# A change to a kernel

A Trainium2 kernel in Tile for eight cores. Each change is traced through the code before it is run; then its result is given, and at the end why.

## The inputs

From the reference program:

~~~python
kernel_name = 'mk_sandwich_d1_jaxref_r8_2bfc5d'
~~~

The reference program's inputs, by name, type and shape, before any split over the cores:

~~~text
L0_attn_x: bfloat16 [8, 512, 128]
L0_attn_wq: bfloat16 [1, 128, 128]
L0_attn_wk: bfloat16 [1, 128, 128]
L0_attn_wv: bfloat16 [1, 128, 128]
L0_attn_wo: bfloat16 [1, 128, 128]
L0_ffn_g1: bfloat16 [128]
L0_ffn_g2: bfloat16 [128]
L0_ffn_w_down: bfloat16 [128, 64]
L0_ffn_wq: bfloat16 [64, 64]
L0_ffn_wk: bfloat16 [64, 64]
L0_ffn_wv: bfloat16 [64, 64]
L0_ffn_w_up: bfloat16 [64, 128]
L0_ffn_router_w: bfloat16 [128, 8]
L0_ffn_w1: bfloat16 [8, 128, 256]
L0_ffn_w2: bfloat16 [8, 256, 128]
L0_ffn_w3: bfloat16 [8, 128, 256]
~~~

## The kernel

This version passes the check below.

~~~python
import numpy as np
import ml_dtypes
from concourse import mybir
F32 = mybir.dt.float32
F16 = mybir.dt.float16
BF = mybir.dt.bfloat16
AF = mybir.ActivationFunctionType
ALU = mybir.AluOpType
AX = mybir.AxisListType
EPS = 1e-5
def input_shard_spec():
    return {"L0_attn_x": (("core_a", "core_b", "hbm"), None, None)}
def _tables():
    f32 = np.float32
    pos = np.arange(512, dtype=f32)
    fr = np.power(f32(10000.0), -np.arange(64, dtype=f32) / f32(64)).astype(f32)
    ang = (pos[None, :] * fr[:, None]).astype(f32)
    c, s = np.cos(ang), np.sin(ang)
    m = f32(128.0 ** -0.5)
    ropeA = np.stack([np.concatenate([c, c], 0) * m, np.concatenate([-s, s], 0) * m], 1)
    inv = (f32(1.0) / np.power(f32(10000.0), np.arange(0, 4, 2, dtype=f32) / f32(4))).astype(f32)
    a2 = (pos[None, :] * inv[:, None]).astype(f32)
    ropeB = np.zeros((128, 2, 512), f32)
    for f in range(2):
        ropeB[:64, f] = np.cos(a2[f])[None]
        ropeB[64:, f] = np.sin(a2[f])[None]
    ropeB *= f32(0.5 ** 0.5)
    ident = np.eye(128, dtype=f32)
    i = np.arange(128)
    h = i % 64
    j64 = np.arange(64)
    r = i % 32
    I2 = (h[:, None] == j64[None, :]).astype(f32)
    maskA = np.where(i[None, :] <= i[:, None], 0.0, -1e30)
    maskR = np.where(j64[None, :] <= h[:, None], 0.0, -1e30)
    maskE = np.where(j64[None, :] >= h[:, None], 0.0, -1e30)
    cols = np.zeros((128, 10), f32)
    for s in range(2):
        cols[:, s] = ((r < 24) & ((r % 8) // 4 == s)) | (r == 24 + s)
        cols[:, 2 + s] = i // 64 == s
    cols[:, 4] = -1.0 * ((r >= 8) & (r < 16))
    cols[:, 5] = -1.0 * ((r >= 16) & (r < 24)) + ((r == 24) | (r == 25))
    cols[:, 6] = (r == 24) | (r == 25)
    cols[:, 7] = EPS
    cols[:, 8] = EPS * EPS
    cols[:, 9] = np.e
    sel8 = np.zeros((128, 8, 128), f32)
    for e in range(8):
        sel8[e, e, :] = 1.0
    c16 = np.concatenate([ident, I2, ropeA.reshape(128, -1)], 1).astype(np.float16)
    cb = np.concatenate([maskA, maskR, maskE], 1).astype(ml_dtypes.bfloat16)
    c32 = np.concatenate([cols, ident, ropeB.reshape(128, -1)], 1).astype(f32)
    return c16, cb, c32, sel8[:8].reshape(8, -1).astype(np.float16)
def kernel(tc, ins, outs):
    nc = tc.nc
    out = outs[0]
    c16n, cbn, c32n, sel8n = [np.ascontiguousarray(a) for a in _tables()]
    c16d = nc.inline_tensor(c16n, name="c16tab")
    cbd = nc.inline_tensor(cbn, name="cbtab")
    c32d = nc.inline_tensor(c32n, name="c32tab")
    sel8d = nc.inline_tensor(sel8n, name="sel8tab")
    x = ins["L0_attn_x"]
    with (
        tc.sbuf_pool(name="sb", bufs=1) as sb,
        tc.sbuf_pool(name="wk", bufs=3) as wk,
        tc.psum_pool(name="ps", bufs=1) as ps,
    ):
        def S(shape, dt, name):
            return sb.tile(shape, dt, name=name)
        def W(shape, dt, name):
            return wk.tile(shape, dt, name=name)
        def rs():
            return ps.tile([128, 512], F32, name="rs", tag="rs", bufs=3)
        def es():
            return ps.tile([128, 512], F32, name="es", tag="es", bufs=3)
        def mm(shape, dt=F32):
            return ps.tile(shape, dt, name="mt", tag="mt", bufs=2)
        nc.scalar.preload_act_table_set("natural_log_exp_and_others")
        x_sb = S([128, 4, 128], BF, "x_sb")
        c16 = S([128, c16n.shape[1]], F16, "c16")
        c32 = S([128, c32n.shape[1]], F32, "c32")
        cb = S([128, 256], BF, "cb")
        sel8 = S([8, 8, 128], F16, "sel8")
        wA = S([128, 4, 128], BF, "wA")
        wAs = S([128, 2, 128], BF, "wAs")
        wB = S([128, 2, 64], BF, "wB")
        wv = S([64, 64], BF, "wv")
        wd = S([128, 2, 64], BF, "wd")
        gb = S([128, 2], BF, "gb")
        wup = S([64, 128], BF, "wup")
        rw = S([128, 8], BF, "rw")
        w1 = S([128, 8, 256], BF, "w1")
        w3 = S([128, 8, 256], BF, "w3")
        w2 = S([128, 8, 2, 128], BF, "w2")
        nc.sync.dma_start(out=x_sb[:], in_=x[0].rearrange("(t p) d -> p t d", p=128))
        nc.scalar.dma_start(out=c32[:, 0:138], in_=c32d[:, 0:138])
        nc.sync.dma_start(out=c16[:], in_=c16d[:, :])
        nc.scalar.dma_start(out=wA[:, 0, :], in_=ins["L0_attn_wq"][0])
        nc.sync.dma_start(out=wA[:, 1, :], in_=ins["L0_attn_wk"][0])
        nc.scalar.dma_start(out=wA[:, 2, :], in_=ins["L0_attn_wv"][0])
        nc.sync.dma_start(out=wA[:, 3, :], in_=ins["L0_attn_wo"][0])
        nc.sync.dma_start(out=cb[:], in_=cbd[:, :])
        nc.sync.dma_start(out=gb[:, 0:1], in_=ins["L0_ffn_g1"].rearrange("(p o) -> p o", o=1))
        nc.sync.dma_start(out=wd[:, 0, :], in_=ins["L0_ffn_w_down"][:, :])
        nc.gpsimd.dma_start(out=c32[:, 138:], in_=c32d[:, 138:])
        for n, nm in enumerate(("L0_ffn_wq", "L0_ffn_wk")):
            nc.gpsimd.dma_start(out=wB[0:64, n, :], in_=ins[nm][:, :])
            nc.gpsimd.dma_start(out=wB[64:128, n, :], in_=ins[nm][:, :])
        nc.sync.dma_start(out=wv[:], in_=ins["L0_ffn_wv"][:, :])
        nc.sync.dma_start(out=wup[:], in_=ins["L0_ffn_w_up"][:, :])
        nc.sync.dma_start(out=gb[:, 1:2], in_=ins["L0_ffn_g2"].rearrange("(p o) -> p o", o=1))
        nc.sync.dma_start(out=rw[:], in_=ins["L0_ffn_router_w"][:, :])
        nc.sync.dma_start(out=sel8[:], in_=sel8d[:, :].rearrange("p (e j) -> p e j", e=8))
        nc.sync.dma_start(out=w1[:], in_=ins["L0_ffn_w1"].rearrange("e d f -> d e f"))
        nc.sync.dma_start(out=w3[:], in_=ins["L0_ffn_w3"].rearrange("e d f -> d e f"))
        nc.sync.dma_start(out=w2[:], in_=ins["L0_ffn_w2"].rearrange("e (c f) d -> f e c d", f=128))
        id16 = c16[:, 0:128]
        I2 = c16[:, 128:192]
        ropeA = c16[:, 192:1216].rearrange("p (k t) -> p k t", k=2)
        slotm = c32[:, 0:2]
        halfm = c32[:, 2:4]
        lomq, lomk, onesk = c32[:, 4:5], c32[:, 5:6], c32[:, 6:7]
        epsb, eps2b = c32[:, 7:8], c32[:, 8:9]
        id32 = c32[:, 10:138]
        ropeB = c32[:, 138:1162].rearrange("p (f t) -> p f t", f=2)
        maskA, maskR, maskE = cb[:, 0:128], cb[:, 128:192], cb[:, 192:256]
        WB = S([128, 2, 16, 4, 8], F16, "WB")
        tw = S([128, 2, 32, 4], F16, "tw")
        NM = S([128, 4, 2, 2, 128], F16, "NM")
        vp = S([128, 8, 8, 10], F16, "vp")
        zero = S([128, 256], BF, "zero")
        nc.gpsimd.memset(WB[:], 0.0)
        nc.gpsimd.memset(tw[:], 0.0)
        nc.gpsimd.memset(NM[:], 0.0)
        nc.gpsimd.memset(vp[:], 0.0)
        nc.gpsimd.memset(vp[0:64, :, :, 4:5], 1.0)
        nc.gpsimd.memset(vp[64:128, :, :, 9:10], 1.0)
        nc.gpsimd.memset(zero[:], 0.0)
        g32 = S([128, 2], F32, "g32")
        def rsqrt(dst, src, n, scale=1.0, bias=None):
            l = W([128, n], F32, "lnv")
            nc.scalar.activation(l[:], src, AF.Ln, bias=bias if bias is not None else epsb, scale=scale)
            nc.scalar.activation(dst, l[:], AF.Exp, scale=-0.5)
        stA = S([128, 4, 6], F32, "stA")
        mvA = S([128, 4, 2], F32, "mvA")
        rA = S([128, 4], F32, "rA")
        hA = S([128, 4, 128], F16, "hA")
        hAT = S([128, 512], F16, "hAT")
        for t in range(4):
            nc.vector.bn_stats(stA[:, t, :], x_sb[:, t, :])
            nc.vector.bn_aggr(mvA[:, t, :], stA[:, t, :])
        rsqrt(rA[:], mvA[:, :, 1], 4)
        pt = mm([128, 4, 128], F16)
        for t in range(4):
            nc.vector.tensor_scalar(hA[:, t, :], x_sb[:, t, :], mvA[:, t, 0:1], rA[:, t:t + 1], op0=ALU.subtract, op1=ALU.mult)
            nc.tensor.transpose(pt[:, t, :], hA[:, t, :], id16)
        nc.vector.tensor_copy(wAs[:, :, 0:64], wA[:, 0:2, 64:128])
        nc.vector.tensor_copy(wAs[:, :, 64:128], wA[:, 0:2, 0:64])
        nc.scalar.copy(hAT[:, 0:256], pt[:, 0:2, :].rearrange("p a b -> p (a b)"))
        nc.scalar.copy(hAT[:, 256:512], pt[:, 2:4, :].rearrange("p a b -> p (a b)"))
        pw = mm([128, 128])
        wvT = S([128, 128], BF, "wvT")
        nc.tensor.matmul(pw[:], lhsT=wA[:, 2, :], rhs=id16, start=True, stop=True)
        nc.scalar.copy(wvT[:], pw[:])
        pw2 = mm([128, 128])
        wvo = S([128, 128], F16, "wvo")
        wst = S([128, 6], F32, "wst")
        wmv = S([128, 2], F32, "wmv")
        nc.tensor.matmul(pw2[:], lhsT=wvT[:], rhs=wA[:, 3, :], start=True, stop=True)
        nc.vector.bn_stats(wst[:], pw2[:])
        nc.vector.bn_aggr(wmv[:], wst[:])
        nc.vector.tensor_scalar(wvo[:], pw2[:], wmv[:, 0:1], None, op0=ALU.subtract)
        qkr = S([128, 2, 512], F16, "qkr")
        vA = S([128, 4, 128], F16, "vA")
        for hf in range(2):
            cols = slice(256 * hf, 256 * hf + 256)
            for n in (1, 0):
                p = es()
                for k, w in enumerate((wA, wAs)):
                    nc.tensor.matmul(p[:, 256 * k:256 * k + 256], lhsT=w[:, n, :], rhs=hAT[:, cols], start=True, stop=True)
                tt = W([128, 2, 256], F16, "ropet")
                nc.vector.tensor_tensor(tt[:], p[:].rearrange("p (k t) -> p k t", k=2), ropeA[:, :, cols], ALU.mult)
                nc.vector.tensor_tensor(qkr[:, n, cols], tt[:, 0, :], tt[:, 1, :], ALU.add)
        pv = mm([128, 4, 128])
        for t in range(4):
            nc.tensor.matmul(pv[:, t, :], lhsT=hAT[:, 128 * t:128 * t + 128], rhs=wvo[:], start=True, stop=True)
        nc.scalar.copy(vA[:], pv[:])
        nc.gpsimd.tensor_copy(wd[:, 1, :], wd[:, 0, :])
        nc.gpsimd.tensor_copy(g32[:], gb[:])
        for f in range(2):
            src = wB[:].rearrange("p n (h d) -> p (n h) d", d=4)
            nc.gpsimd.tensor_copy(tw[0:64, f, :, 2 * f:2 * f + 2], src[0:64, :, 2 * f:2 * f + 2])
            nc.gpsimd.tensor_scalar_mul(tw[64:128, f, :, 2 * f:2 * f + 1], src[64:128, :, 2 * f + 1:2 * f + 2], -1.0)
            nc.gpsimd.tensor_copy(tw[64:128, f, :, 2 * f + 1:2 * f + 2], src[64:128, :, 2 * f:2 * f + 1])
            nc.gpsimd.tensor_copy(WB[:, f, :, 0:3, :], tw[:, f].rearrange("p (a s) d -> p a (s d)", s=2).unsqueeze(2).to_broadcast([128, 16, 3, 8]))
        x1 = S([128, 4, 128], F32, "x1")
        z = S([128, 4, 128], F32, "z")
        smA = S([128, 4], F32, "smA")
        es2 = S([128, 4], F32, "es2")
        rr = S([128, 4], F32, "rr")
        PA = [None] * 4
        TA = (3, 2, 1, 0)
        for t in TA:
            N = 128 * (t + 1)
            s = rs()
            nc.tensor.matmul(s[:, :N], lhsT=qkr[:, 0, 128 * t:128 * t + 128], rhs=qkr[:, 1, 0:N], start=True, stop=False)
            nc.tensor.matmul(s[:, N - 128:N], lhsT=id16, rhs=maskA, start=False, stop=True)
            nm = W([128, 1], F32, "nmA")
            nc.vector.tensor_reduce(nm[:], s[:, :N], axis=AX.X, op=ALU.max, negate=True)
            PA[t] = S([128, N], F16, f"PA{t}")
            nc.scalar.activation(PA[t][:], s[:, :N], AF.Exp, bias=nm[:], accum_out=smA[:, t:t + 1])
        rps = {}
        for t in TA:
            N = 128 * (t + 1)
            pT = mm([128, 512], F16)
            for j in range(t + 1):
                nc.tensor.transpose(pT[:, 128 * j:128 * j + 128], PA[t][:, 128 * j:128 * j + 128], id16)
            PTa = W([128, 512], F16, "PTa")
            nc.vector.tensor_copy(PTa[:, :N], pT[:, :N])
            r = es() if t else rs()
            rps[t] = r
            for j in range(t + 1):
                nc.tensor.matmul(r[:, 0:128], lhsT=PTa[:, 128 * j:128 * j + 128], rhs=vA[:, j, :], start=(j == 0), stop=(j == t))
            st = W([128, 6], F32, "st")
            mv = W([128, 2], F32, "mv")
            nc.vector.bn_stats(st[:], r[:, 0:128])
            nc.vector.bn_aggr(mv[:], st[:])
            nc.vector.tensor_scalar(es2[:, t:t + 1], smA[:, t:t + 1], EPS, smA[:, t:t + 1], op0=ALU.mult, op1=ALU.mult)
            rsqrt(rr[:, t:t + 1], mv[:, 1:2], 1, bias=es2[:, t:t + 1])
            nc.vector.scalar_tensor_tensor(x1[:, t, :], r[:, 0:128], rr[:, t:t + 1], x_sb[:, t, :], op0=ALU.mult, op1=ALU.add)
        stB = S([128, 4, 6], F32, "stB")
        mvB = S([128, 4, 2], F32, "mvB")
        rz = S([128, 4], F32, "rz")
        rh = S([128, 4], F32, "rh")
        hB = S([128, 4, 128], F16, "hB")
        hT = S([128, 512], F16, "hBT")
        for t in TA:
            nc.vector.bn_stats(stB[:, t, :], x1[:, t, :])
            nc.vector.bn_aggr(mvB[:, t, :], stB[:, t, :])
        rsqrt(rh[:], mvB[:, :, 1], 4, scale=1.0 + EPS, bias=eps2b)
        rsqrt(rz[:], mvB[:, :, 1], 4)
        pt = mm([128, 4, 128], F16)
        for t in range(4):
            nc.vector.tensor_scalar(hB[:, t, :], x1[:, t, :], mvB[:, t, 0:1], rh[:, t:t + 1], op0=ALU.subtract, op1=ALU.mult)
            nc.tensor.transpose(pt[:, t, :], hB[:, t, :], id16)
        nc.scalar.activation(hT[:], pt[:].rearrange("p a b -> p (a b)"), AF.Copy, scale=g32[:, 0:1])
        for t in range(4):
            nc.gpsimd.tensor_scalar(z[:, t, :], x1[:, t, :], mvB[:, t, 0:1], rz[:, t:t + 1], op0=ALU.subtract, op1=ALU.mult)
        pc = mm([128, 512])
        nc.tensor.matmul(pc[:], lhsT=wd[:].rearrange("p a b -> p (a b)"), rhs=hT[:], start=True, stop=True)
        cs = S([128, 2, 512], F16, "cs")
        for f in range(2):
            nc.vector.tensor_tensor(cs[:, f, :], pc[:], ropeB[:, f, :], ALU.mult)
        cv = S([64, 512], F16, "cv")
        nc.scalar.copy(cv[:], pc[0:64, :])
        qf = S([128, 2, 512], F16, "qf")
        kf = S([128, 2, 512], F16, "kf")
        qm = S([128, 2, 8, 2, 64], F16, "qm")
        km = S([128, 2, 8, 2, 64], F16, "km")
        for T in range(2):
            for n in (1, 0):
                p = es() if n else rs()
                for f in range(2):
                    nc.tensor.matmul(p[:], lhsT=WB[:, f, 8 * n + 4 * T:8 * n + 4 * T + 4].rearrange("p g r c -> p (g r c)"), rhs=cs[:, f, :], start=(f == 0), stop=(f == 1))
                hi = W([128, 512], F16, "hi")
                if n:
                    nc.scalar.activation(hi[:], p[:], AF.Identity, bias=onesk)
                    nc.vector.scalar_tensor_tensor(kf[:, T, :], hi[:], lomk, p[:], op0=ALU.mult, op1=ALU.add)
                else:
                    nc.scalar.copy(hi[:], p[:])
                    nc.vector.scalar_tensor_tensor(qf[:, T, :], hi[:], lomq, p[:], op0=ALU.mult, op1=ALU.add)
            for s in range(2):
                nc.vector.tensor_scalar(qm[:, T, :, s, :], qf[:, T, :].rearrange("p (u i) -> p u i", u=8), slotm[:, s:s + 1], None, op0=ALU.mult)
            for s in range(2):
                nc.gpsimd.tensor_scalar(km[:, T, :, s, :], kf[:, T, :].rearrange("p (u i) -> p u i", u=8), slotm[:, s:s + 1], None, op0=ALU.mult)
        pvb = mm([128, 8, 8, 4])
        wvs = wv[:].rearrange("p (a s d) -> p a s d", s=2, d=4)
        for u in range(8):
            for s in range(2):
                nc.tensor.matmul(pvb[64 * s:64 * s + 64, u].rearrange("p a d -> p (a d)"), lhsT=cv[:, 64 * u:64 * u + 64], rhs=wvs[:, :, s, :], start=True, stop=True)
        for s in range(2):
            r0 = 64 * s
            nc.scalar.copy(vp[r0:r0 + 64, :, :, 5 * s:5 * s + 4], pvb[r0:r0 + 64])
        nmr = S([128, 4, 2, 2, 4], F32, "nmr")
        PW = [128 * (2 * t + 1) + 64 for t in range(4)]
        PT = [S([128, 4, 2, PW[t]], F16, f"PT{t}") for t in range(4)]
        res = S([128, 4, 128], F32, "res")
        tT = S([128, 512], F16, "tT")
        gT = S([8, 512], F16, "gT")
        def row_jobs(t, Ts):
            jobs = []
            per = []
            for ub in range(2):
                per.append([(T, ub) for T in Ts])
            if t == 0:
                per = [per[0] + per[1]]
            for segs in per:
                for g in range(4):
                    jobs.append(("row", t, g, segs))
            return jobs
        def exp_jobs(t, Ts):
            jobs = []
            order = (2, 3, 0, 1)
            if t == 0:
                return [("exp", t, g, [(T, u) for T in Ts for u in range(2)]) for g in order]
            cut = {1: [(0, 4)], 2: [(0, 3), (3, 6)], 3: [(0, 4), (4, 8)]}[t]
            for T in Ts:
                for a, b in cut:
                    for g in order:
                        jobs.append(("exp", t, g, [(T, u) for u in range(a, b)]))
            return jobs
        def emit(jobs):
            st = []
            for kind, t, g, segs in jobs:
                pl, c = [], 0
                for T, u in segs:
                    n = 64 * (2 * t + u + 1) if kind == "row" else (64 if u == 2 * t + 1 else 128)
                    pl.append((T, u, c, n))
                    c += n
                st.append((kind, t, g, pl, c, rs() if kind == "row" else es()))
            for i in range(max(len(s[3]) for s in st)):
                for kind, t, g, pl, c, bank in st:
                    if i >= len(pl):
                        continue
                    T, u, c0, n = pl[i]
                    R = slice(32 * g, 32 * g + 32)
                    if kind == "row":
                        nc.tensor.matmul(bank[:, c0:c0 + n], lhsT=qm[R, T, 2 * t + u].rearrange("p s i -> p (s i)"), rhs=kf[R, T, 0:n], start=(i == 0), stop=False, skip_group_check=True)
                    else:
                        nc.tensor.matmul(bank[:, c0:c0 + n], lhsT=km[R, T, u].rearrange("p s i -> p (s i)"), rhs=qf[R, T, 128 * t + 128 - n:128 * t + 128], start=(i == 0), stop=(i == len(pl) - 1 and u < 2 * t), skip_group_check=True)
            for kind, t, g, pl, c, bank in st:
                for T, u, c0, n in pl:
                    if kind == "row":
                        nc.tensor.matmul(bank[:, c0 + n - 64:c0 + n], lhsT=id16, rhs=maskR, start=False, stop=((T, u, c0, n) == pl[-1]), skip_group_check=True)
                    elif u >= 2 * t:
                        nc.tensor.matmul(bank[:, c0:c0 + 64], lhsT=id16, rhs=maskE, start=False, stop=((T, u, c0, n) == pl[-1]), skip_group_check=True)
            for kind, t, g, pl, c, bank in st:
                if kind == "row":
                    for ub in range(2):
                        ss = [s for s in pl if s[1] == ub]
                        if not ss:
                            continue
                        c0, n, k = ss[0][2], ss[0][3], len(ss)
                        T0 = ss[0][0]
                        nc.vector.tensor_reduce(nmr[:, t, T0:T0 + k, ub, g], bank[:, c0:c0 + k * n].rearrange("p (k n) -> p k n", k=k), axis=AX.X, op=ALU.max, negate=True)
                else:
                    T, u = pl[0][0], pl[0][1]
                    if t == 0:
                        o = PT[t][:, g].rearrange("p a b -> p (a b)")
                    else:
                        o = PT[t][:, g, T, 128 * u:128 * u + c]
                    nc.scalar.activation(o, bank[:, 0:c], AF.Exp)
        def run(rows, exps):
            rows, exps = list(rows), list(exps)
            nb = max((len(rows) + 1) // 2, (len(exps) + 1) // 2)
            ir = ie = 0
            for b in range(nb):
                jr = -(-len(rows) * (b + 1) // nb)
                je = -(-len(exps) * (b + 1) // nb)
                emit(rows[ir:jr] + exps[ie:je])
                ir, ie = jr, je
        def nm_phase(t, Ts):
            T0, k = Ts[0], len(Ts)
            o = NM[:, t, T0:T0 + k].rearrange("p a u (g r) -> p (a u) g r", g=4)[:, :, :, 24:26]
            nc.vector.tensor_tensor(o, nmr[:, t, T0:T0 + k].rearrange("p a u g -> p (a u) g").unsqueeze(3).to_broadcast([128, 2 * k, 4, 2]),
                                    halfm.unsqueeze(1).unsqueeze(1).to_broadcast([128, 2 * k, 4, 2]), ALU.mult)
            p = mm([128, 2, 2, 64])
            for T in Ts:
                for u in range(2):
                    nc.tensor.matmul(p[:, T, u, :], lhsT=NM[:, t, T, u, :], rhs=I2, start=True, stop=True)
            q = qf[:, T0:T0 + k, 128 * t:128 * t + 128]
            nc.vector.tensor_tensor(q, p[:, T0:T0 + k].rearrange("p a u i -> p a (u i)"), q, ALU.add)
        def pv_phase(t, o, Ts):
            for T in Ts:
                for g in range(4):
                    a = 4 * T + g
                    for u in range(2 * t + 1):
                        nc.tensor.matmul(o[:, a, :], lhsT=PT[t][:, g, T, 128 * u:128 * u + 128], rhs=vp[:, u, a, :], start=(a == 0 and u == 0), stop=False, skip_group_check=True)
                    nc.tensor.matmul(o[64:128, a, :], lhsT=PT[t][:, g, T, PW[t] - 64:], rhs=vp[:, 2 * t + 1, a, :], start=False, stop=(a == 7), skip_group_check=True)
        def post(t):
            tk = slice(128 * t, 128 * t + 128)
            o = mm([128, 8, 10])
            pv_phase(t, o, (0, 1))
            oh = o[:].rearrange("p a (s d) -> p (a s) d", s=2)
            ri = W([128, 16], F32, "ri")
            nc.vector.reciprocal(ri[:], oh[:, :, 4])
            on = W([128, 64], F16, "on")
            nc.vector.tensor_tensor(on[:].rearrange("p (h d) -> p h d", d=4), oh[:, :, 0:4], ri[:].unsqueeze(2).to_broadcast([128, 16, 4]), ALU.mult)
            pT = mm([64, 128], F16)
            nc.tensor.transpose(pT[:], on[:], id16)
            oT = W([64, 128], F16, "oTb")
            nc.scalar.copy(oT[:], pT[:])
            pu = mm([128, 128])
            nc.tensor.matmul(pu[:], lhsT=oT[:], rhs=wup[:], start=True, stop=True)
            nc.vector.tensor_tensor(res[:, t, :], pu[:], z[:, t, :], ALU.add)
            sq = W([128, 128], F16, "sq")
            ss = W([128, 1], F32, "ss")
            nc.scalar.activation(sq[:], res[:, t, :], AF.Square, accum_out=ss[:])
            rt = W([128, 1], F32, "rt")
            rsqrt(rt[:], ss[:], 1, scale=1.0 / 128.0)
            t16 = W([128, 128], F16, "t16")
            nc.vector.tensor_scalar(t16[:], res[:, t, :], rt[:], None, op0=ALU.mult)
            p = mm([128, 128], F16)
            nc.tensor.transpose(p[:], t16[:], id16)
            nc.scalar.activation(tT[:, tk], p[:], AF.Copy, scale=g32[:, 1:2])
            pl = mm([128, 8])
            nc.tensor.matmul(pl[:], lhsT=tT[:, tk], rhs=rw[:], start=True, stop=True)
            lg = W([128, 8], F32, "lg")
            nc.vector.tensor_copy(lg[:], pl[:])
            m8 = W([128, 8], F32, "m8")
            nc.vector.max(m8[:], lg[:])
            ng = W([128, 1], F32, "ng")
            nc.vector.tensor_scalar(ng[:], m8[:, 0:1], -1.0, None, op0=ALU.mult)
            ex = W([128, 8], F32, "ex")
            nc.scalar.activation(ex[:], lg[:], AF.Exp, bias=ng[:])
            ge = W([128, 8], F32, "ge")
            gs = W([128, 1], F32, "gs")
            nc.vector.scalar_tensor_tensor(ge[:], lg[:], m8[:, 1:2], ex[:], op0=ALU.is_ge, op1=ALU.mult, accum_out=gs[:])
            gr = W([128, 1], F32, "gr")
            nc.vector.reciprocal(gr[:], gs[:])
            ga = W([128, 8], F16, "ga")
            nc.vector.tensor_scalar(ga[:], ge[:], gr[:], None, op0=ALU.mult)
            pg = mm([8, 128], F16)
            nc.tensor.transpose(pg[:], ga[:], id16)
            nc.vector.tensor_copy(gT[:, tk], pg[:])
        phases = [(3, (0,)), (3, (1,)), (2, (0,)), (2, (1,)), (1, (0, 1)), (0, (0, 1))]
        prev = []
        for n, (t, Ts) in enumerate(phases):
            run(row_jobs(t, Ts), prev)
            nm_phase(t, Ts)
            if n == 2:
                pass
            if n >= 1:
                pt_, pTs = phases[n - 1]
                if pTs[-1] == 1:
                    post(pt_)
            prev = exp_jobs(t, Ts)
        run([], prev)
        post(0)
        mine = S([128, 4, 128], BF, "mine")
        every = S([128, 8, 512], BF, "every")
        y = mm([128, 4, 128])
        for hf in (1, 0):
            hc = slice(256 * hf, 256 * hf + 256)
            yh = y[:, 2 * hf:2 * hf + 2, :]
            nc.tensor.matmul(yh.rearrange("p a b -> p (a b)"), lhsT=zero[:, 0:128], rhs=zero[:], start=True, stop=False, skip_group_check=True)
            for e in range(8):
                pg = mm([128, 256])
                nc.tensor.matmul(pg[:], lhsT=sel8[:, e, :], rhs=gT[:, hc], start=True, stop=True)
                tg = W([128, 256], F16, "tg")
                nc.vector.tensor_tensor(tg[:], pg[:], tT[:, hc], ALU.mult)
                a = es()
                b = rs()
                for c in range(2):
                    nc.tensor.matmul(a[:, 256 * c:256 * c + 256], lhsT=w1[:, e, 128 * c:128 * c + 128], rhs=tT[:, hc], start=True, stop=True)
                for c in range(2):
                    nc.tensor.matmul(b[:, 256 * c:256 * c + 256], lhsT=w3[:, e, 128 * c:128 * c + 128], rhs=tg[:], start=True, stop=True)
                sa = W([128, 512], F16, "sa")
                nc.scalar.activation(sa[:], a[:], AF.Silu)
                hd = W([128, 512], F16, "hd")
                nc.vector.tensor_tensor(hd[:], b[:], sa[:], ALU.mult)
                for c in range(2):
                    for t in range(2):
                        nc.tensor.matmul(yh[:, t, :], lhsT=hd[:, 256 * c + 128 * t:256 * c + 128 * t + 128], rhs=w2[:, e, c, :], start=False, stop=(e == 7 and c == 1), skip_group_check=True)
        nc.scalar.preload_act_table_set("natural_log_exp_and_others")
        stF = S([128, 4, 6], F32, "stF")
        mvF = S([128, 4, 2], F32, "mvF")
        rf = S([128, 4], F32, "rf")
        fin = S([128, 4, 128], F32, "fin")
        nc.vector.tensor_tensor(fin[:], y[:], res[:], ALU.add)
        for t in range(4):
            nc.vector.bn_stats(stF[:, t, :], fin[:, t, :])
            nc.vector.bn_aggr(mvF[:, t, :], stF[:, t, :])
        rsqrt(rf[:], mvF[:, :, 1], 4)
        for t in range(4):
            fn = W([128, 128], F32, "fn")
            nc.vector.tensor_scalar(fn[:], fin[:, t, :], mvF[:, t, 0:1], rf[:, t:t + 1], op0=ALU.subtract, op1=ALU.mult)
            nc.vector.tensor_tensor(mine[:, t, :], fn[:], x1[:, t, :], ALU.add)
        with tc.collective(replica_groups=[list(range(8))], shared_outs=[every[:]], sems=1) as cc:
            (recv,) = cc.sems
            cc.remote_dma_broadcast_einops(every[:], mine[:].rearrange("p a b -> p (a b)"), remote_sem=recv, repeat="R p f -> S p R f")
            cc.wait_inc(recv, 16, acquire=[every[:]])
        nc.sync.dma_start(out=out[:, :, :].rearrange("b (t p) d -> p (b t) d", p=128), in_=every[:].rearrange("p r (t d) -> p (r t) d", t=4))
~~~

## The check

Each version is built for the chip and then run in the instruction-level simulator with its race detector on. The run must end, and the outputs must be finite and agree with the reference within bounds. A version can fail by a data race, a semaphore race, a deadlock, NaN or inf, wrong values, a read of memory that it has not written, or a refusal by the build. The simulator fills memory that was never written with NaN and refuses most reads of bytes that still belong to an earlier tile. Tile gives a tile its slot at its first write; tiles of one tag take their slots in the order in which the code first writes them, while other ready work may be reordered; a deadlock over slots is found when the kernel is built. The race detector takes semaphore waits and drains, with what follows from them, as order. Queue order serves between TensorE's matmuls and transposes, except in the row-tile case below; on another engine it does not order a compute instruction's write after an earlier compute instruction's read, whatever the distance. It also counts as data races, when nothing orders them, two engines on one PSUM bank and 32-partition quadrant, reads included; two matmuls from different row tiles of one tiling mode into one bank and quadrant; and two Pool instructions in which different Q7 cores both read or both write the same 16 partitions, the cores being counted from each operand's start partition. A wait on an engine's compute instruction covers its earlier compute instructions. Most reads of SBUF or PSUM bytes last written under another tensor's name are refused, padding included.

## Change 1, to the kernel above

~~~diff
--- before.py
+++ after.py
@@ -128,7 +128,7 @@
         tw = S([128, 2, 32, 4], F16, "tw")
         NM = S([128, 4, 2, 2, 128], F16, "NM")
         vp = S([128, 8, 8, 10], F16, "vp")
-        zero = S([128, 256], BF, "zero")
+        zero = S([128, 512], BF, "zero")
         nc.gpsimd.memset(WB[:], 0.0)
         nc.gpsimd.memset(tw[:], 0.0)
         nc.gpsimd.memset(NM[:], 0.0)
@@ -350,20 +350,13 @@
                     else:
                         o = PT[t][:, g, T, 128 * u:128 * u + c]
                     nc.scalar.activation(o, bank[:, 0:c], AF.Exp)
-        def run(rows, exps):
-            rows, exps = list(rows), list(exps)
-            nb = max((len(rows) + 1) // 2, (len(exps) + 1) // 2)
-            ir = ie = 0
-            for b in range(nb):
-                jr = -(-len(rows) * (b + 1) // nb)
-                je = -(-len(exps) * (b + 1) // nb)
-                emit(rows[ir:jr] + exps[ie:je])
-                ir, ie = jr, je
-        def nm_phase(t, Ts):
+        def nm_expand(t, Ts):
             T0, k = Ts[0], len(Ts)
             o = NM[:, t, T0:T0 + k].rearrange("p a u (g r) -> p (a u) g r", g=4)[:, :, :, 24:26]
             nc.vector.tensor_tensor(o, nmr[:, t, T0:T0 + k].rearrange("p a u g -> p (a u) g").unsqueeze(3).to_broadcast([128, 2 * k, 4, 2]),
                                     halfm.unsqueeze(1).unsqueeze(1).to_broadcast([128, 2 * k, 4, 2]), ALU.mult)
+        def nm_apply(t, Ts):
+            T0, k = Ts[0], len(Ts)
             p = mm([128, 2, 2, 64])
             for T in Ts:
                 for u in range(2):
@@ -377,7 +370,11 @@
                     for u in range(2 * t + 1):
                         nc.tensor.matmul(o[:, a, :], lhsT=PT[t][:, g, T, 128 * u:128 * u + 128], rhs=vp[:, u, a, :], start=(a == 0 and u == 0), stop=False, skip_group_check=True)
                     nc.tensor.matmul(o[64:128, a, :], lhsT=PT[t][:, g, T, PW[t] - 64:], rhs=vp[:, 2 * t + 1, a, :], start=False, stop=(a == 7), skip_group_check=True)
-        def post(t):
+        tg = S([128, 8, 512], F16, "tg")
+        magic = S([128, 9], F32, "magic")
+        nc.gpsimd.memset(magic[:, 0:8], float(np.e))
+        nc.gpsimd.memset(magic[:, 8:9], -0.5)
+        def post(t, pool_math):
             tk = slice(128 * t, 128 * t + 128)
             o = mm([128, 8, 10])
             pv_phase(t, o, (0, 1))
@@ -386,10 +383,12 @@
             nc.vector.reciprocal(ri[:], oh[:, :, 4])
             on = W([128, 64], F16, "on")
             nc.vector.tensor_tensor(on[:].rearrange("p (h d) -> p h d", d=4), oh[:, :, 0:4], ri[:].unsqueeze(2).to_broadcast([128, 16, 4]), ALU.mult)
+            yield
             pT = mm([64, 128], F16)
             nc.tensor.transpose(pT[:], on[:], id16)
             oT = W([64, 128], F16, "oTb")
             nc.scalar.copy(oT[:], pT[:])
+            yield
             pu = mm([128, 128])
             nc.tensor.matmul(pu[:], lhsT=oT[:], rhs=wup[:], start=True, stop=True)
             nc.vector.tensor_tensor(res[:, t, :], pu[:], z[:, t, :], ALU.add)
@@ -397,22 +396,35 @@
             ss = W([128, 1], F32, "ss")
             nc.scalar.activation(sq[:], res[:, t, :], AF.Square, accum_out=ss[:])
             rt = W([128, 1], F32, "rt")
-            rsqrt(rt[:], ss[:], 1, scale=1.0 / 128.0)
+            if pool_math:
+                v = W([128, 1], F32, "vv")
+                nc.vector.tensor_scalar(v[:], ss[:], 1.0 / 128.0, EPS, op0=ALU.mult, op1=ALU.add)
+                nc.gpsimd.tensor_tensor(rt[:], v[:], magic[:, 8:9], ALU.pow)
+            else:
+                rsqrt(rt[:], ss[:], 1, scale=1.0 / 128.0)
             t16 = W([128, 128], F16, "t16")
             nc.vector.tensor_scalar(t16[:], res[:, t, :], rt[:], None, op0=ALU.mult)
+            yield
+            yield
             p = mm([128, 128], F16)
             nc.tensor.transpose(p[:], t16[:], id16)
             nc.scalar.activation(tT[:, tk], p[:], AF.Copy, scale=g32[:, 1:2])
+            yield
             pl = mm([128, 8])
             nc.tensor.matmul(pl[:], lhsT=tT[:, tk], rhs=rw[:], start=True, stop=True)
             lg = W([128, 8], F32, "lg")
             nc.vector.tensor_copy(lg[:], pl[:])
             m8 = W([128, 8], F32, "m8")
             nc.vector.max(m8[:], lg[:])
-            ng = W([128, 1], F32, "ng")
-            nc.vector.tensor_scalar(ng[:], m8[:, 0:1], -1.0, None, op0=ALU.mult)
             ex = W([128, 8], F32, "ex")
-            nc.scalar.activation(ex[:], lg[:], AF.Exp, bias=ng[:])
+            if pool_math:
+                d = W([128, 8], F32, "dd")
+                nc.vector.tensor_scalar(d[:], lg[:], m8[:, 0:1], None, op0=ALU.subtract)
+                nc.gpsimd.tensor_tensor(ex[:], magic[:, 0:8], d[:], ALU.pow)
+            else:
+                ng = W([128, 1], F32, "ng")
+                nc.vector.tensor_scalar(ng[:], m8[:, 0:1], -1.0, None, op0=ALU.mult)
+                nc.scalar.activation(ex[:], lg[:], AF.Exp, bias=ng[:])
             ge = W([128, 8], F32, "ge")
             gs = W([128, 1], F32, "gs")
             nc.vector.scalar_tensor_tensor(ge[:], lg[:], m8[:, 1:2], ex[:], op0=ALU.is_ge, op1=ALU.mult, accum_out=gs[:])
@@ -420,48 +432,94 @@
             nc.vector.reciprocal(gr[:], gs[:])
             ga = W([128, 8], F16, "ga")
             nc.vector.tensor_scalar(ga[:], ge[:], gr[:], None, op0=ALU.mult)
+            yield
+            yield
             pg = mm([8, 128], F16)
             nc.tensor.transpose(pg[:], ga[:], id16)
             nc.vector.tensor_copy(gT[:, tk], pg[:])
+            yield
+        def gating(hf):
+            hc = slice(256 * hf, 256 * hf + 256)
+            for e in range(0, 8, 2):
+                pg = mm([128, 2, 256])
+                for i in range(2):
+                    nc.tensor.matmul(pg[:, i, :], lhsT=sel8[:, e + i, :], rhs=gT[:, hc], start=True, stop=True)
+                gb16 = W([128, 2, 256], F16, "gb16")
+                nc.scalar.copy(gb16[:], pg[:])
+                for i in range(2):
+                    nc.gpsimd.tensor_tensor(tg[:, e + i, hc], gb16[:, i, :], tT[:, hc], ALU.mult)
+                yield
+        bg = []
+        def advance():
+            for g in list(bg):
+                if next(g, "end") == "end":
+                    bg.remove(g)
+                else:
+                    break
         phases = [(3, (0,)), (3, (1,)), (2, (0,)), (2, (1,)), (1, (0, 1)), (0, (0, 1))]
-        prev = []
-        for n, (t, Ts) in enumerate(phases):
-            run(row_jobs(t, Ts), prev)
-            nm_phase(t, Ts)
-            if n == 2:
-                pass
-            if n >= 1:
-                pt_, pTs = phases[n - 1]
-                if pTs[-1] == 1:
-                    post(pt_)
-            prev = exp_jobs(t, Ts)
-        run([], prev)
-        post(0)
+        LAG = 1
+        msched = tc.manual_schedule(engines={mybir.EngineType.PE})
+        msched.__enter__()
+        rq = []
+        for p, (t, Ts) in enumerate(phases):
+            js = row_jobs(t, Ts)
+            for i in range(0, len(js), 2):
+                rq.append((js[i:i + 2], p if i + 2 >= len(js) else None))
+        eq = []
+        pend = None
+        while rq or eq or pend is not None:
+            jr, closes = rq.pop(0) if rq else ([], None)
+            je = []
+            opens = None
+            if eq:
+                je, opens = eq.pop(0)
+            emit(jr + je)
+            if pend is not None:
+                nm_apply(*phases[pend])
+                js = exp_jobs(*phases[pend])
+                for i in range(0, len(js), 2):
+                    eq.append((js[i:i + 2], phases[pend] if i + 2 >= len(js) else None))
+                pend = None
+            if closes is not None:
+                nm_expand(*phases[closes])
+                pend = closes
+            advance()
+            if opens is not None and opens[1][-1] == 1:
+                bg.append(post(opens[0], opens[0] == 0))
+                if opens[0] == 2:
+                    bg.append(gating(1))
         mine = S([128, 4, 128], BF, "mine")
         every = S([128, 8, 512], BF, "every")
         y = mm([128, 4, 128])
+        bg.append(gating(0))
+        prev = None
+        def finish_y(hf, e, hd):
+            for c in range(2):
+                for t in range(2):
+                    nc.tensor.matmul(y[:, 2 * hf + t, :], lhsT=hd[:, 256 * c + 128 * t:256 * c + 128 * t + 128], rhs=w2[:, e, c, :], start=False, stop=(e == 7 and c == 1), skip_group_check=True)
+        nc.tensor.matmul(y[:].rearrange("p a b -> p (a b)"), lhsT=zero[:, 0:128], rhs=zero[:], start=True, stop=False, skip_group_check=True)
         for hf in (1, 0):
+            if hf == 0:
+                while bg:
+                    advance()
             hc = slice(256 * hf, 256 * hf + 256)
-            yh = y[:, 2 * hf:2 * hf + 2, :]
-            nc.tensor.matmul(yh.rearrange("p a b -> p (a b)"), lhsT=zero[:, 0:128], rhs=zero[:], start=True, stop=False, skip_group_check=True)
             for e in range(8):
-                pg = mm([128, 256])
-                nc.tensor.matmul(pg[:], lhsT=sel8[:, e, :], rhs=gT[:, hc], start=True, stop=True)
-                tg = W([128, 256], F16, "tg")
-                nc.vector.tensor_tensor(tg[:], pg[:], tT[:, hc], ALU.mult)
                 a = es()
                 b = rs()
                 for c in range(2):
                     nc.tensor.matmul(a[:, 256 * c:256 * c + 256], lhsT=w1[:, e, 128 * c:128 * c + 128], rhs=tT[:, hc], start=True, stop=True)
                 for c in range(2):
-                    nc.tensor.matmul(b[:, 256 * c:256 * c + 256], lhsT=w3[:, e, 128 * c:128 * c + 128], rhs=tg[:], start=True, stop=True)
+                    nc.tensor.matmul(b[:, 256 * c:256 * c + 256], lhsT=w3[:, e, 128 * c:128 * c + 128], rhs=tg[:, e, hc], start=True, stop=True)
                 sa = W([128, 512], F16, "sa")
                 nc.scalar.activation(sa[:], a[:], AF.Silu)
                 hd = W([128, 512], F16, "hd")
                 nc.vector.tensor_tensor(hd[:], b[:], sa[:], ALU.mult)
-                for c in range(2):
-                    for t in range(2):
-                        nc.tensor.matmul(yh[:, t, :], lhsT=hd[:, 256 * c + 128 * t:256 * c + 128 * t + 128], rhs=w2[:, e, c, :], start=False, stop=(e == 7 and c == 1), skip_group_check=True)
+                if prev:
+                    finish_y(*prev)
+                prev = (hf, e, hd)
+                advance()
+        finish_y(*prev)
+        msched.__exit__(None, None, None)
         nc.scalar.preload_act_table_set("natural_log_exp_and_others")
         stF = S([128, 4, 6], F32, "stF")
         mvF = S([128, 4, 2], F32, "mvF")
~~~

### Trace

1. Hunks in order.
   - `zero` grows from 256 to 512 BF columns.
   - `run` is removed, and `nm_phase` is split into `nm_expand` (DVE, writes `NM`) and `nm_apply` (PE into an `mt` bank, DVE into `qf`).
   - New single tiles: `tg` [128, 8, 512] F16 and `magic` [128, 9] F32, the latter filled by two Pool memsets.
   - `post` becomes a generator with yields and a `pool_math` branch that uses Pool `pow`.
   - `gating(hf)` is new: PE into an `mt` bank, ACT into `gb16`, Pool into `tg`.
   - `bg`/`advance` step the generators, and a queue loop replaces the phase loop, under a manual PE schedule.
   - The expert loop now reads `tg[:, e, hc]`, delays the `y` matmuls by one expert, and clears `y` with one 512-column matmul.

2. Space. `tg` adds 8192 bytes per partition, `gb16` 3 × 1024, `zero` 512, and the small tiles little. The largest group, `PT`, is 16 × (192+448+704+960) = 36,864 bytes, and the weights and tables are a few KiB each. The sum is far from 208 KiB. PSUM stays at 3 `rs` + 3 `es` + 2 `mt` = 8 banks.

3. New operands. The Pool `pow` takes `v`, `d`, `magic` and `rt`/`ex`, all in SBUF. `gating` reads PSUM by `nc.scalar.copy(gb16[:], pg[:])`, and Pool then sees only `gb16` and `tT`. The Trainium skill's PSUM page bars GpSimd from PSUM, and no Pool line here has a PSUM operand. `magic` is fully written by columns 0:8 and 8:9 before any use. `pg` [128, 2, 256] F32 is 2048 bytes, one bank.

4. Row queue. For t = 3, 2, 1 each phase gives 2 × 4 = 8 row jobs, so 4 pairs; t = 0 gives 4 jobs, so 2 pairs. `rq` holds 5 × 4 + 2 = 22 entries, with closes at entries 3, 7, 11, 15, 19 and 21. Exp jobs: t = 3 and t = 2 give 2 cuts × 4 = 8 per phase, t = 1 gives 2 T × 1 cut × 4 = 8, and t = 0 gives 4. In pairs that is 4, 4, 4, 4, 4, 2.

5. Can `emit` be called with nothing, making `max` fail?
   - Iteration 3 closes phase 0. Iteration 4 emits rows, applies and fills `eq`. Phase 0 exps run in iterations 5–8.
   - Phase 1 is pushed at 8 and runs 9–12; phase 2 runs 13–16; phase 3 runs 17–20; phase 4 is pushed at 20 and runs 21–24.
   - Phase 5 closes at 21 and is pushed at 22. Iteration 22 still emits a phase 4 pair, and phase 5 runs at 25 and 26.
   - Every iteration has at least one job, so the call is safe. The loop ends after iteration 26.

6. Is `qf` modified before a reader that needs the old value? Row jobs read `qm` and `kf`, not `qf`. Exp jobs for a phase enter `eq` only after `nm_apply(*phases[pend])`. The split is sound there.

7. Slots of `mt`. In each generator segment every `mt` tile is written and read before the next yield: `o` is finished at `on`, `pT` at `oT`, `pu` at `res`, `p` at `tT`, `pl` at `lg`, `pg` at `gT` or `gb16`. No such tile stays live across a yield. `y` then holds one slot to the end, and later segments can turn over in the other one. No cycle is seen.

8. `y` clearing. One zero matmul with `start=True` covers 512 F32 columns, the whole bank; all later `y` matmuls use `start=False`. By the Trainium skill's PSUM page they add where bits are set, so both halves accumulate from zero.

9. Segments of `post`. Counting yields:
   - 1 after `on`, 2 after `oT`, 3 and 4 after `t16`;
   - 5 after the `tT` write, 6 and 7 after `ga`, 8 after the `gT` write.

   One more `next` ends it. `advance` steps through finished generators but stops at the first live one by `break`, because a yielded None is not "end". So one segment per call is run, and the list is served in order.

10. Schedule of `bg`.
    - `opens` at iteration 12 is `(3, (1,))`, so `post(3)` is appended after that iteration's `advance`. Iterations 13–20 run its eight segments.
    - At 20, `post(2)` and `gating(1)` are appended.
    - Iteration 21 ends `post(3)` and runs segment 1 of `post(2)`. Iterations 22–26 run its segments 2–6.
    - At 24 `post(1)` and at 26 `post(0)` are appended.

    At loop exit, `post(2)` stands at yield 6, and `gating(1)` has not executed one line.

11. Expert loop, first trip. `gating(0)` is appended; the drain is guarded by `if hf == 0:` and does not run for hf = 1. With `hc` = 256:512 and e = 0, the `a` matmuls read `tT[:, 256:512]`: columns 384:512 came from `post(3)` at iteration 17 and 256:384 from `post(2)` at 25, so these are written.

12. The `b` matmuls read `rhs=tg[:, e, hc]`, i.e. `tg[:, 0, 256:512]`. Who wrote it? The only writer of the new `tg` is `nc.gpsimd.tensor_tensor(tg[:, e + i, hc], ...)` inside `gating`, and no memset covers it. By step 10 no `gating` line has been issued.

13. Could a later write be placed before this read? Program order makes the read come first, so dependency tracking would at most hold the later Pool write behind it. `advance` after e = 0 runs segment 7, after e = 1 segment 8, and after e = 2 it ends `post(2)` and issues the write for experts 0 and 1. Experts 0, 1 and 2 thus all read `tg` before any write. At e = 3, `tg` experts 0, 1 exist but expert 3 does not: still unwritten. Later pairs are written after e = 3 (2, 3), e = 4 (4, 5) and e = 5 (6, 7), so only e = 5 (just covered), 6 and 7 read in time.

14. Second half. For hf = 0 the drain runs `post(1)`, `post(0)` and `gating(0)` completely, so `tg[:, :, 0:256]` is written before its reads. That half is sound.

15. Weighing. The unwritten read of `tg` at hf = 1, e = 0 follows from fixed Python counts, independent of engine timing. Tile's slot is given at first write, so this read precedes even the slot; the build might reject it, but the printed rules name it as a read of unwritten memory. NaN or wrong values would only follow from it. The forecast is a failure by reading memory never written.

Verdict before the run: it reads memory that it has not written, or goes out of bounds (chance of passing: 4 in 100).

### Result

The version read memory that it had not written, or went out of bounds.

~~~text
concourse.bass_interp.WorkerFailure: Worker process crashed during simulation: 1 (exit code 1), 2 (exit code 1), 3 (exit code 1), 4 (exit code 1), 5 (exit code 1), 6 (exit code 1), 7 (exit code 1), 8 (exit code 1)
Worker 1 raised RuntimeError: Attempt to read data for sbuf tensor tg_448 (id: 99) accessed memory that's uninitialized
(The other workers' errors are in this exception's `raised`, and on stderr.)
~~~

## Trying a fix

Step 12 found this fault. The message's `tg_448` is the single tile `tg`; the number is a name suffix and `id: 99` an identifier, neither a column. A repair must finish `gating(1)` before the hf = 1 experts, so the drain belongs at both halves' start.

~~~diff
--- before.py
+++ after.py
@@ -500,7 +500,6 @@
         nc.tensor.matmul(y[:].rearrange("p a b -> p (a b)"), lhsT=zero[:, 0:128], rhs=zero[:], start=True, stop=False, skip_group_check=True)
         for hf in (1, 0):
-            if hf == 0:
-                while bg:
-                    advance()
+            while len(bg) > 3 * hf:
+                advance()
             hc = slice(256 * hf, 256 * hf + 256)
             for e in range(8):
~~~

At hf = 1 `bg` holds five generators: `post(2)`, `gating(1)`, `post(1)`, `post(0)`, `gating(0)`. Draining to three ends the first two, so `tg[:, :, 256:512]` is written; hf = 0 still drains all. `y` keeps one `mt` slot, and every segment frees the other. No space is added. The remaining risk is a fault that the crash hid, such as Pool `pow` in `post(0)` or the interleaved `post(1)`; a pass is likely. Chance of passing: 88 in 100.

The patched version passed the check.

The run confirms that the read of unwritten `tg` is gone; the patched version was not run on a chip. The patch cures the fault, giving up the interleaving of `post(2)`'s tail and `gating(1)` with the hf = 1 experts. "A repair must finish `gating(1)`" is too strong: with experts 0 and 1 written before the loop, one pair per `advance` keeps ahead. A drain to that point would also do.

## Why change 1 failed

The deciding rule comes from the check: a version can fail by a read of memory that it has not written, and here the read of `tg` was refused. Before the change each expert wrote its own `tg` by `nc.vector.tensor_tensor(tg[:], pg[:], tT[:, hc], ALU.mult)` just ahead of the `b` matmuls, so no count of generator steps mattered.

By the code, a chip would multiply leftover bytes into `b` and on into `y`, so it would be harmed too (not run).

The trace in hindsight. Steps 10 to 13 decided it, and their counts hold on a recount.

Step 14 is false for the failing version in "the drain runs `post(1)`, `post(0)` and `gating(0)` completely". `gating(1)` ends in the advance after e = 6, which also runs `post(1)` segment 1, and the advance after e = 7 runs segment 2. Of `post(1)` the drain runs only the rest, and it runs `post(0)` and `gating(0)` whole, so the conclusion for `hf` = 0 stands.

Step 15's "the build might reject it" is settled: the failure came in simulation. The patched version passed with the Pool `pow` and the interleaved `post(1)` in it.

To carry over. When inline work is moved into generators stepped by a scheduler, count the steps taken before each consumer is issued, and check that each writer comes before its consumer. Where a drain is to ensure that, it must stand before the first consumer that needs it and not only before a later one.
